# A change to a kernel

A Trainium2 kernel in raw Bass. Each change is traced through the code before it is run; then its result is given, and at the end why.

## The kernel

This version passes the check below. Parts that the changes do not touch are left out, as marked.

~~~python
from contextlib import ExitStack
import numpy as np
import concourse.bass as bass
from concourse import mybir
F32 = mybir.dt.float32
F32R = mybir.dt.float32r
I32 = mybir.dt.int32
ALU = mybir.AluOpType
ACT = mybir.ActivationFunctionType
AX = mybir.AxisListType
P = 128
B, S, D = 8, 512, 256
# ... lines 13 to 23 left out
class Stage:
    before = None
    def __init__(self, nc, ctx, tag):
        self.nc, self.ctx, self.tag, self.sems = nc, ctx, tag, []
        self.old, Stage.before = Stage.before, self
# ... lines 29 to 33 left out
    def clear_old(self, pool):
        if self.old is not None:
            for sem in self.old.sems:
                pool.sem_clear(sem)
    def sb(self, name, shape, dt=F32):
        return self.ctx.enter_context(self.nc.sbuf_tensor(f"{self.tag}_{name}", shape, dt))
    def ps(self, name, shape=(P, BANK), dt=F32):
        return self.ctx.enter_context(self.nc.psum_tensor(f"{self.tag}_{name}", list(shape), dt))
    def sem(self, name):
        sem = self.held.enter_context(self.nc.semaphore(f"{self.tag}_{name}"))
        self.sems.append(sem)
        return sem
    def dge_sem(self, name):
        return self.nc.alloc_semaphore(f"{self.tag}_{name}")
class Chain:
    def __init__(self, eng, sem):
        self.eng, self.sem, self.n = eng, sem, 0
# ... lines 51 to 58 left out
def recurrent_layers(nc, xT, gate_w, cols, h_out):
    with ExitStack() as ctx:
        st = Stage(nc, ctx, "rec")
# ... lines 62 to 70 left out
        R = st.sb("R", shape)
        I = st.sb("I", shape)
# ... lines 73 to 129 left out
        def _(pool):
# ... lines 131 to 135 left out
            def conv_start(u):
# ... lines 137 to 144 left out
                for c in range(DC):
                    nc.gpsimd.tensor_scalar(XC[u % 2][:, c], H[:, c, GB * g:GB * (g + 1), PAD:], CV[:, l, c, TAPS - 1:TAPS],
                                            CV[:, l, c, COL_CONV_B:COL_CONV_B + 1], ALU.mult, ALU.add).then_inc(s_conv0, 1)
# ... lines 148 to 273 left out
        def _(dve):
            own = Chain(dve, s_dve)
            def conv(u):
                l, g = where(u)
                dve.wait_ge(s_conv0, DC * (u + 1))
                for tap in range(TAPS - 1):
                    if tap:
                        dve.wait_ge(s_dve, own.n)
                    for c in range(DC):
                        ins = nc.vector.scalar_tensor_tensor(
                            out=XC[u % 2][:, c], in0=H[:, c, GB * g:GB * (g + 1), PAD - 3 + tap:PAD - 3 + tap + S],
                            scalar=CV[:, l, c, tap:tap + 1], in1=XC[u % 2][:, c], op0=ALU.mult, op1=ALU.add)
# ... lines 286 to 290 left out
            def decay(u):
# ... lines 292 to 300 left out
                for c in range(DC):
                    for b in range(GB):
                        scan = nc.vector.tensor_tensor_scan(M[:, c, b, 1:], LA[:, c, b], floor[:], 0.0, ALU.add, ALU.max)
# ... lines 304 to 306 left out
            def state(u):
# ... lines 308 to 313 left out
                for c in range(DC):
                    for b in range(GB):
                        scan = nc.vector.tensor_tensor_scan(HS[u % 2][:, c, b], RT[u % 2][:, c, b], IX[u % 2][:, c, b],
                                                            0.0, ALU.mult, ALU.add)
# ... lines 318 to 339 left out
QT = 4
GROUPS = TILES // QT
T_LAG = 3
def join(nc, tag, x, ys, out, ident, *, yT=None, rms_w=None, affine=None, outT=None, router=None, logits=None, bufs=GROUPS):
    N = bufs
    with ExitStack() as ctx:
        st = Stage(nc, ctx, tag)
        X = [st.sb(f"X{k}", [P, QT, D]) for k in range(N)]
        Y = [st.sb(f"Y{k}", [P, QT, D]) for k in range(N)]
# ... lines 349 to 367 left out
        if router is not None:
            E = router.shape[1]
# ... lines 370 to 379 left out
        s_y = st.sem("y_ready")
# ... lines 381 to 400 left out
        def _(sp):
            def load(q):
# ... lines 403 to 411 left out
                if ys is not None:
                    for dst, y in zip((Y, Y2)[0:len(ys)] if len(ys) > 1 else (Y,), ys):
# ... lines 414 to 428 left out
            for q in range(GROUPS):
# ... lines 430 to 432 left out
                sp.dma_start(tokens(out, q), Y[q % N][:]).then_inc(s_st[q % N], 16)
# ... lines 434 to 442 left out
        def _(pool):
            for k, value in enumerate((LN_EPS, RMS_EPS, affine[0] if affine is not None else LN_EPS)):
                nc.gpsimd.memset(eps[:, k:k + 1], value).then_inc(s_eps, 1)
            st.clear_old(pool)
            if affine is not None:
                pool.wait_ge(s_w, 16 * weights)
                for q in range(GROUPS):
                    pool.wait_ge(s_x[q % N], loads * (q // N + 1))
                    nc.gpsimd.tensor_tensor(X[q % N][:], X[q % N][:], WB[:, 1:2].to_broadcast([P, QT, D]), ALU.add).then_inc(s_xb, 1)
            if ys is not None and len(ys) > 1:
                for q in range(GROUPS):
                    pool.wait_ge(s_x[q % N], loads * (q // N + 1))
                    nc.gpsimd.tensor_tensor(Y[q % N][:], Y[q % N][:], Y2[q % N][:], ALU.add).then_inc(s_y2, 1)
        @block.tensor
        def _(pe):
            def y_transposes(q):
                pe.wait_ge(s_yt_in[q % 2], 16 * (q // 2 + 1))
                for pair in range(QT // 2):
                    n = QT // 2 * q + pair
                    if n >= QT:
                        pe.wait_ge(s_y, 2 * (n - QT + 1))
# ... lines 464 to 469 left out
            def z_transposes(q):
                pe.wait_ge(s_z, QT * (q + 1))
                for c in range(DC):
                    if q >= 1:
                        pe.wait_ge(s_zc, DC * (q - 1) + c + 1)
                    for j in range(QT):
                        mm = nc.tensor.transpose(z_ps[c][:, j * P:(j + 1) * P], Y[q % N][:, j, c * P:(c + 1) * P], ident[:])
# ... lines 477 to 537 left out
        def _(dve):
# ... lines 539 to 552 left out
            def y_moments(q):
# ... lines 554 to 556 left out
                moments(Y[q % N], stats1, mv1, q, s_mv1)
            def add(q):
# ... lines 559 to 564 left out
                if rms_w is not None:
# ... lines 566 to 570 left out
                    for j in range(QT):
                        n = QT // 2 * q + j // 2
                        nc.vector.scalar_tensor_tensor(out=Y[k][:, j], in0=y_ps[n % QT][:, (j % 2) * D:(j % 2 + 1) * D],
                                                       scalar=rstd1[:, k, j], in1=WB[:, 0], op0=ALU.mult, op1=ALU.mult).then_inc(s_y, 1)
                    dve.wait_ge(s_y, QT * (q + 1))
                if affine is not None:
                    dve.wait_ge(s_mv1, q + 1)
                    dve.wait_ge(s_rstd1, q + 1)
                    for j in range(QT):
                        own.n += 1
                        nc.vector.tensor_scalar(Y[k][:, j], Y[k][:, j], mv1[:, k, j, 0:1], rstd1[:, k, j],
                                                ALU.subtract, ALU.mult).then_inc(s_dve, 1)
                    dve.wait_ge(s_dve, own.n)
                    own.after(nc.vector.tensor_tensor(Y[k][:], Y[k][:], WB[:, 0:1].to_broadcast([P, QT, D]), ALU.mult))
                    dve.wait_ge(s_xb, q + 1)
                nc.vector.tensor_tensor(Y[k][:], X[k][:], Y[k][:], ALU.add).then_inc(s_sum, 1)
                dve.wait_ge(s_sum, q + 1)
                moments(Y[k], stats, mv, q, s_mv)
            def normalise(q):
# ... lines 590 to 592 left out
                for j in range(QT):
                    nc.vector.tensor_scalar(Y[k][:, j], Y[k][:, j], mv[:, k, j, 0:1], rstd[:, k, j],
# ... lines 595 to 597 left out
            for step in range(GROUPS + 2):
                if affine is not None and step < GROUPS:
                    y_moments(step)
                if 0 <= step - 1 < GROUPS:
                    add(step - 1)
# ... lines 603 to 616 left out
SLOTS_AT_ONCE = 4
def slot_tiles(experts, choices):
    most = (T * choices - experts) // P + experts
    return -(-most // SLOTS_AT_ONCE) * SLOTS_AT_ONCE
# ... lines 621 to 633 left out
def route(nc, tag, E, K, C, logits, bias, comb_out, TOK, TE, background=(), zeroed=()):
    NT = slot_tiles(E, K)
    CAP = T // E
    with ExitStack() as ctx:
        st = Stage(nc, ctx, tag)
# ... lines 639 to 642 left out
        OH = [st.sb(f"OH{k}", big) for k in range(K)]
# ... lines 644 to 654 left out
        thr = st.sb("thr", [P, E], I32)
        if K == 1:
            bits = st.sb("bits", [P, 3, E], I32)
            cand = st.sb("cand", [P, 3, E], I32)
# ... lines 659 to 661 left out
        pick = st.sb("pick", [P, E], I32)
# ... lines 663 to 667 left out
        SI = st.sb("SI", [P, K, TILES], I32)
        LO_I = st.sb("LO_I", [P, K, TILES], I32)
        HI_I = st.sb("HI_I", [P, K, TILES], I32)
        LO = st.sb("LO", [P, K, TILES])
        HI = st.sb("HI", [P, K, TILES])
        SF = st.sb("SF", [P, K, TILES])
        TEF = st.sb("TEF", [1, NT, E])
        TES = st.sb("TES", [1, NT])
        AB = st.sb("AB", [P, NT])
        LOH = [st.sb(f"LOH{h}", [P, SLOTS_AT_ONCE, P]) for h in range(2)]
        HOH = [st.sb(f"HOH{h}", [P, SLOTS_AT_ONCE, NT]) for h in range(2)]
# ... lines 679 to 700 left out
        TURNS = TILES * K // SLOTS_AT_ONCE
# ... lines 702 to 719 left out
        def _(pool):
# ... lines 721 to 729 left out
            st.clear_old(pool)
# ... lines 731 to 735 left out
        def _(pe):
# ... lines 737 to 746 left out
            if K == 1:
                with pe.Fori(0, BITS // 2) as i:
# ... lines 749 to 755 left out
            def fill(g, half, first=False, last=False):
                pe.wait_ge(s_oh, g + 1)
                for r in range(SLOTS_AT_ONCE):
                    pe.wait_ge(s_loh, g * SLOTS_AT_ONCE + (r + 1))
                    nc.tensor.matmul(tok_ps[:, 0:NT], LOH[half][:, r], HOH[half][:, r],
                                     start=first and r == 0, stop=last and r == SLOTS_AT_ONCE - 1).then_inc(s_free, 1)
            for g in range(2):
                fill(g, g, first=g == 0)
            with pe.Fori(1, TURNS // 2 - 1) as h:
# ... lines 765 to 769 left out
        def _(dve):
# ... lines 771 to 779 left out
            def rank_of(out):
                after(v.tensor_tensor_scan(flat(A2), flat(KEEP), tot_ps[:, 0:E * TILES], 0.0, ALU.mult, ALU.add))
                after(v.tensor_tensor(flat(out), flat(A2), tot_ps[:, 0:E * TILES], ALU.subtract))
                after(v.tensor_tensor(flat(out), flat(out), rank_ps[:, 0:E * TILES], ALU.add))
# ... lines 784 to 790 left out
            if bias is not None:
                dve.wait_ge(s_b, 16)
                after(v.tensor_tensor(LB[:], logits[:], BI[:].unsqueeze(1).to_broadcast([P, TILES, E]), ALU.add))
# ... lines 794 to 799 left out
            after(v.tensor_reduce(m1[:], LB[:], AX.X, ALU.add))
            after(v.reciprocal(m2[:], m1[:]))
            after(v.tensor_tensor(PR[:], LB[:].rearrange("p j e -> p e j"), over_e(m2[:]), ALU.mult))
            if K == 1:
# ... lines 804 to 806 left out
                with dve.Fori(0, BITS // 2) as i:
# ... lines 808 to 813 left out
                    v.tensor_reduce(cnt3[:], A3[:], AX.X, ALU.add).then_inc(s_mask, 1)
# ... lines 815 to 817 left out
                    v.tensor_reduce(need[:], need3[:].rearrange("p c e -> p e c"), AX.X, ALU.add).then_inc(s_dve, 1)
                    dve.wait_ge(s_dve, i * 7 + (n0 + 4))
                    v.tensor_tensor(pick[:], need[:], bits[:, 0], ALU.mult).then_inc(s_dve, 1)
                    dve.wait_ge(s_dve, i * 7 + (n0 + 5))
                    v.tensor_tensor(thr[:], thr[:], pick[:], ALU.bitwise_or).then_inc(s_dve, 1)
                    v.tensor_scalar(bits[:], bits[:], 2, None, ALU.logical_shift_right).then_inc(s_dve, 1)
                    dve.wait_ge(s_dve, i * 7 + (n0 + 7))
                own.n += BITS // 2 * 7
                step[0] = BITS // 2
                after(v.tensor_tensor(SEL[:], PR[:], over_j(thr[:].bitcast(F32)), ALU.is_gt))
                counted(v.tensor_reduce(cnt[:], SEL[:], AX.X, ALU.add))
                after(v.tensor_scalar(need[:], cnt_ps[:, 0:E], -1.0, float(CAP), ALU.mult, ALU.add))
                counted(v.tensor_tensor(A[:], PR[:], over_j(thr[:].bitcast(F32)), ALU.is_equal))
                rank_of(RANK)
                after(v.tensor_tensor(RANK[:], RANK[:], over_j(need[:]), ALU.is_lt))
                after(v.tensor_tensor(RANK[:], RANK[:], A[:], ALU.mult))
                after(v.tensor_tensor(SEL[:], SEL[:], RANK[:], ALU.add))
                after(v.tensor_reduce(m1[:], SEL[:].rearrange("p e j -> p j e"), AX.X, ALU.max))
                after(v.tensor_scalar(m2[:], m1[:], -1.0, 1.0, ALU.mult, ALU.add))
                after(v.tensor_tensor(SEL[:], SEL[:], over_e(m2[:]), ALU.max))
                after(v.tensor_tensor(V[:], PR[:], SEL[:], ALU.mult))
                after(v.scalar_tensor_tensor(out=flat(V), in0=flat(SEL), scalar=-1.0, in1=flat(V), op0=ALU.add, op1=ALU.add))
                best(V, OH[0])
                counted(v.tensor_copy(SEL[:], OH[0][:]))
                v.tensor_tensor(CB[:].rearrange("p j e -> p e j"), OH[0][:], PR[:], ALU.mult).then_inc(s_comb, 1)
            else:
                after(v.tensor_copy(V[:], PR[:]))
                for k in range(K):
                    best(V, OH[k])
                    after(v.scalar_tensor_tensor(out=flat(V), in0=flat(OH[k]), scalar=-2.0, in1=flat(V), op0=ALU.mult, op1=ALU.add))
                after(v.tensor_tensor(A[:], OH[0][:], OH[1][:], ALU.add))
                for k in range(2, K - 1):
                    after(v.tensor_tensor(A[:], A[:], OH[k][:], ALU.add))
                counted(v.tensor_tensor(SEL[:], A[:], OH[K - 1][:], ALU.add))
                after(v.tensor_tensor(CB[:].rearrange("p j e -> p e j"), SEL[:], PR[:], ALU.mult))
                after(v.tensor_reduce(m1[:], CB[:], AX.X, ALU.add))
                after(v.reciprocal(m2[:], m1[:]))
                v.tensor_tensor(CB[:], CB[:], m2[:].unsqueeze(2).to_broadcast([P, TILES, E]), ALU.mult).then_inc(s_comb, 1)
            rank_of(RANK)
            after(v.tensor_scalar(pick[:], A2[:, :, TILES - 1], float(P - 1), None, ALU.add))
            after(v.tensor_scalar(pick[:], pick[:], 7, None, ALU.arith_shift_right))
            after(v.tensor_copy(ntile[:], pick[:]))
            after(v.tensor_tensor_scan(cumt[:], onesE[:], ntile[:], 0.0, ALU.mult, ALU.add))
            after(v.tensor_tensor(base[:], cumt[:], ntile[:], ALU.subtract))
            after(v.tensor_scalar(base[:], base[:], float(P), None, ALU.mult))
            after(v.tensor_tensor(RANK[:], RANK[:], over_j(base[:]), ALU.add))
            for k in range(K):
                after(v.tensor_tensor(A[:], RANK[:], OH[k][:], ALU.mult))
                after(v.tensor_reduce(SF[:, k], A[:].rearrange("p e j -> p j e"), AX.X, ALU.add))
            after(v.tensor_copy(SI[:], SF[:]))
            after(v.tensor_scalar(LO_I[:], SI[:], P - 1, None, ALU.bitwise_and))
            after(v.tensor_scalar(HI_I[:], SI[:], 7, None, ALU.arith_shift_right))
            after(v.tensor_copy(HI[:], HI_I[:]))
            after(v.tensor_copy(LO[:], LO_I[:]))
            after(v.tensor_tensor(TEF[:], cumt[0:1].unsqueeze(1).to_broadcast([1, NT, E]),
                                  C["iota"][0:1, 0:NT].unsqueeze(2).to_broadcast([1, NT, E]), ALU.is_le))
            after(v.tensor_reduce(TES[:], TEF[:], AX.X, ALU.add))
            after(v.tensor_scalar(TE[:], TES[:], float(E - 1), None, ALU.min))
            def one_hots(g, half):
                if not isinstance(g, int) or g >= 2:
                    dve.wait_ge(s_free, SLOTS_AT_ONCE * (g - 1))
                hi = HI[:, 0, bass.ds(g * SLOTS_AT_ONCE, SLOTS_AT_ONCE)].unsqueeze(2) if K == 1 else HI[:, :, bass.ds(g, 1)]
                wide = [P, SLOTS_AT_ONCE, NT]
                v.tensor_tensor(HOH[half][:], C["iota"][:, 0:NT].unsqueeze(1).to_broadcast(wide), hi.to_broadcast(wide),
                                ALU.is_equal).then_inc(s_oh, 1)
                for r in range(SLOTS_AT_ONCE):
                    k, j = (0, bass.ds(g * SLOTS_AT_ONCE + r, 1)) if K == 1 else (r, bass.ds(g, 1))
                    v.tensor_scalar(LOH[half][:, r], C["iota"][:, 0:P], LO[:, k, j], C["token"][:, j],
                                    ALU.is_equal, ALU.mult).then_inc(s_loh, 1)
            for g in range(2):
                one_hots(g, g)
            with dve.Fori(1, TURNS // 2) as h:
                for half in range(2):
                    one_hots(h * 2 + half, half)
            dve.wait_ge(s_free, TURNS * SLOTS_AT_ONCE)
            after(v.tensor_scalar(AB[:], tok_ps[:, 0:NT], 0.0, float(2 * T), ALU.is_equal, ALU.mult))
            after(v.scalar_tensor_tensor(out=TOK[:], in0=tok_ps[:, 0:NT], scalar=-1.0, in1=AB[:], op0=ALU.add, op1=ALU.add))
F = 512
FC = F // P
W_EXPERT = DC * F
def wait(eng, sem, value):
    if not isinstance(value, int) or value > 0:
# ... lines 900 to 910 stand in the diff
        HT = [st.sb(f"HT{r}", [P, FC, P]) for r in range(2)]
        Y = [st.sb(f"Y{r}", [P, D]) for r in range(R)]
        if biases is not None:
            B1 = st.sb("B1", [P, E * F])
            B2 = st.sb("B2", [P, E * D])
        xt_ps = [st.ps(f"xt_ps{r}", (P, D)) for r in range(2)]
        h_ps = [st.ps(f"h_ps{r}") for r in range(2)]
        ht_ps = [st.ps(f"ht_ps{r}") for r in range(2)]
# ... lines 919 to 926 stand in the diff
        s_h_mm = st.sem("hidden_product")
        s_hb = st.sem("hidden_biased")
        s_h = st.sem("gelu_ready")
        s_ht_mm = st.sem("hidden_transposed")
        s_ht = st.sem("hidden_transpose_copied")
        s_y_mm = st.sem("out_product")
        s_yb = st.sem("out_biased")
        s_y = st.sem("rows_ready")
        s_sc = [st.dge_sem(f"rows_scattered{k}") for k in range(2)]
        block = ctx.enter_context(nc.Block())
        def scattered(g, r):
            return g * (R // 2) + r // 2
        @block.sync
        def _(sp):
            if biases is not None:
                sp.dma_start(B1[:], biases[0].rearrange("e f -> (e f)").partition_broadcast(P)).then_inc(s_bias, 16)
                sp.dma_start(B2[:], biases[1].rearrange("e f -> (e f)").partition_broadcast(P)).then_inc(s_bias, 16)
        @block.gpsimd
        def _(pool):
            last_token = nc.gpsimd.alloc_register(f"{tag}_last_token")
# ... lines 947 to 984 stand in the diff
        def _(pe):
            def x_transposes(n, r, lap):
                pe.wait_ge(s_xg[r], (lap + 1) * 16)
                wait(pe, s_xt, n - 1)
                for c in range(DC):
                    mm = nc.tensor.transpose(xt_ps[r % 2][:, c * P:(c + 1) * P], XG[r][:, c * P:(c + 1) * P], ident[:])
                mm.then_inc(s_xt_mm, 1)
            def expert_of(n):
                return pe.value_load(TE[0:1, bass.ds(n, 1)], min_val=0, max_val=E - 1)
            def hidden(n, r, e):
                pe.wait_ge(s_xt, n + 1)
                wait(pe, s_h, n - 1)
                for c in range(DC):
                    mm = nc.tensor.matmul(h_ps[r % 2][:], XT[r % 2][:, c], W1[:, bass.ds(e * W_EXPERT + c * F, F)],
                                          start=(c == 0), stop=(c == DC - 1))
                mm.then_inc(s_h_mm, 1)
            def hidden_transposes(n, r):
                pe.wait_ge(s_h, n + 1)
                wait(pe, s_ht, n - 1)
                for f in range(FC):
                    mm = nc.tensor.transpose(ht_ps[r % 2][:, f * P:(f + 1) * P], HB[r % 2][:, f * P:(f + 1) * P], ident[:])
                mm.then_inc(s_ht_mm, 1)
            def rows(n, r, e):
                pe.wait_ge(s_ht, n + 1)
                wait(pe, s_y, n - 1)
                for f in range(FC):
                    mm = nc.tensor.matmul(y_ps[r % 2][:], HT[r % 2][:, f], W2[:, bass.ds(e * W_EXPERT + f * D, D)],
                                          start=(f == 0), stop=(f == FC - 1))
                mm.then_inc(s_y_mm, 1)
            for s, n in w_loaded:
                pe.wait_ge(s, n)
            x_transposes(0, 0, 0)
            hidden(0, 0, expert_of(0))
            x_transposes(1, 1, 0)
            def lap(g, last=False):
                e = expert_of(g * R)
                for r in range(R):
                    n = g * R + r
                    if not (last and r == R - 1):
                        e_next = expert_of(n + 1)
                    hidden_transposes(n, r)
                    if not (last and r == R - 1):
                        hidden(n + 1, (r + 1) % R, e_next)
                    if not (last and r >= R - 2):
                        x_transposes(n + 2, (r + 2) % R, g if r < R - 2 else g + 1)
                    rows(n, r, e)
                    e = e_next
            lap(0)
            with pe.Fori(1, NT // R - 1) as g:
                lap(g)
            lap(NT // R - 1, last=True)
        @block.scalar
        def _(act):
            act.preload_act_table_set("gelu_and_others")
            def x_copy(n, r):
                act.wait_ge(s_xt_mm, n + 1)
                wait(act, s_h_mm, n - 1)
                nc.scalar.copy(XT[r % 2][:].rearrange("p c t -> p (c t)"), xt_ps[r % 2][:]).then_inc(s_xt, 1)
            def gelu(n, r):
                if biases is None:
                    act.wait_ge(s_h_mm, n + 1)
                    wait(act, s_ht_mm, n - 1)
                    nc.scalar.activation(HB[r % 2][:], h_ps[r % 2][:], ACT.Gelu).then_inc(s_h, 1)
                else:
                    act.wait_ge(s_hb, n + 1)
                    nc.scalar.activation(HB[r % 2][:], HB[r % 2][:], ACT.Gelu).then_inc(s_h, 1)
            def gate(n, r, g):
                e = act.value_load(TE[0:1, bass.ds(n, 1)], min_val=0, max_val=E - 1)
                if biases is None:
                    act.wait_ge(s_y_mm, n + 1)
                    wait(act, s_sc[r % 2], (scattered(g, r) - 1) * 16)
                    src = y_ps[r % 2]
                else:
                    act.wait_ge(s_yb, n + 1)
                    src = Y[r]
                nc.scalar.activation(Y[r][:], src[:], ACT.Copy, scale=XG[r][:, bass.ds(e + D, 1)]).then_inc(s_y, 1)
            x_copy(0, 0)
            gelu(0, 0)
            x_copy(1, 1)
            def lap(g, last=False):
                for r in range(R):
                    n = g * R + r
                    if not (last and r == R - 1):
                        gelu(n + 1, (r + 1) % R)
                    if not (last and r >= R - 2):
                        x_copy(n + 2, (r + 2) % R)
                    gate(n, r, g)
            lap(0)
            with act.Fori(1, NT // R - 1) as g:
                lap(g)
            lap(NT // R - 1, last=True)
        @block.vector
        def _(dve):
            def hidden_bias(n, r):
                if biases is None:
                    return
                e = dve.value_load(TE[0:1, bass.ds(n, 1)], min_val=0, max_val=E - 1)
                dve.wait_ge(s_h_mm, n + 1)
                wait(dve, s_ht_mm, n - 1)
                nc.vector.tensor_tensor(HB[r % 2][:], h_ps[r % 2][:], B1[:, bass.ds(e * F, F)], ALU.add).then_inc(s_hb, 1)
            def hidden_copy(n, r):
                dve.wait_ge(s_ht_mm, n + 1)
                wait(dve, s_y_mm, n - 1)
                nc.vector.tensor_copy(HT[r % 2][:].rearrange("p f t -> p (f t)"), ht_ps[r % 2][:]).then_inc(s_ht, 1)
            def out_bias(n, r, g):
                if biases is None:
                    return
                e = dve.value_load(TE[0:1, bass.ds(n, 1)], min_val=0, max_val=E - 1)
                dve.wait_ge(s_y_mm, n + 1)
                wait(dve, s_sc[r % 2], (scattered(g, r) - 1) * 16)
                nc.vector.tensor_tensor(Y[r][:], y_ps[r % 2][:], B2[:, bass.ds(e * D, D)], ALU.add).then_inc(s_yb, 1)
            if biases is not None:
                dve.wait_ge(s_bias, 32)
            hidden_bias(0, 0)
            def lap(g, last=False):
                for r in range(R):
                    n = g * R + r
                    hidden_copy(n, r)
                    if not (last and r == R - 1):
                        hidden_bias(n + 1, (r + 1) % R)
                    out_bias(n, r, g)
            lap(0)
            with dve.Fori(1, NT // R - 1) as g:
                lap(g)
            lap(NT // R - 1, last=True)
H = 16
DH = D // H
KC = S // P
SCALE = float(D) ** -0.5
HG = 4
NGROUPS = B * H // HG
VW = DH + 1
REL_A, REL_B = S // H + 8 * (KC - 1), 2 * H - 1
def projections(nc, xT, wq, wk, wv, qk, V):
    with ExitStack() as ctx:
        st = Stage(nc, ctx, "prj")
        W = st.sb("W", [P, 3, DC, D])
        X = [st.sb(f"X{k}", [P, DC, S]) for k in range(2)]
        HI = [st.sb(f"HI{k}", [P, 2, DC, S], F32R) for k in range(2)]
        LO = [st.sb(f"LO{k}", [P, 2, DC, S], F32R) for k in range(2)]
        qk_ps = [st.ps(f"qk_ps{k}") for k in range(4)]
        v_ps = [st.ps(f"v_ps{k}") for k in range(2)]
        s_w = st.sem("weights_loaded")
        s_x = [st.sem(f"x_loaded{k}") for k in range(2)]
        s_qk = st.sem("qk_product")
        s_hi = st.sem("high_ready")
        s_lo = st.sem("low_ready")
        s_vmm = st.sem("v_product")
        s_v = st.sem("v_ready")
        s_st = [st.sem(f"qk_stored{k}") for k in range(2)]
        block = ctx.enter_context(nc.Block())
        NP = 2 * DC
        @block.sync
        def _(sp):
            for m, w in enumerate((wq, wk, wv)):
                sp.dma_start(W[:, m], w.rearrange("(c p) o -> p c o", p=P)).then_inc(s_w, 16)
            def store(b):
                for part, (tile, ready) in enumerate(((HI, s_hi), (LO, s_lo))):
                    sp.wait_ge(ready, NP * (b + 1))
                    for m in range(2):
                        dst = qk[m, part].rearrange("(c p) t -> p c t", p=P)[:, :, b * S:(b + 1) * S]
                        sp.dma_start(dst, tile[b % 2][:, m].bitcast(F32)).then_inc(s_st[b % 2], 16)
            for b in range(B):
                if b >= 2:
                    sp.wait_ge(s_qk, NP * (b - 1))
                    sp.wait_ge(s_vmm, 2 * (b - 1))
                sp.dma_start(X[b % 2][:], xT.rearrange("(c p) t -> p c t", p=P)[:, :, b * S:(b + 1) * S]).then_inc(s_x[b % 2], 16)
                if b >= 1:
                    store(b - 1)
            store(B - 1)
            for k in range(2):
                sp.wait_ge(s_st[k], 64 * B // 2)
        @block.gpsimd
        def _(pool):
            nc.gpsimd.memset(V[:, :, :, DH:VW], 1.0)
            st.clear_old(pool)
        @block.tensor
        def _(pe):
            pe.wait_ge(s_w, 48)
            for b in range(B):
                pe.wait_ge(s_x[b % 2], 16 * (b // 2 + 1))
                for m in range(2):
                    for o in range(DC):
                        n = m * DC + o
                        if b >= 1:
                            pe.wait_ge(s_lo, NP * (b - 1) + n + 1)
                            pe.wait_ge(s_hi, NP * (b - 1) + n + 1)
                        for c in range(DC):
                            mm = nc.tensor.matmul(qk_ps[n][:], W[:, m, c, o * P:(o + 1) * P], X[b % 2][:, c],
                                                  start=(c == 0), stop=(c == DC - 1))
                        mm.then_inc(s_qk, 1)
                for half in range(2):
                    if b >= 1:
# ... lines 1178 to 1206 left out
def relative_part(nc, rel, V, ident, out, background=()):
    with ExitStack() as ctx:
        st = Stage(nc, ctx, "rel")
# ... lines 1210 to 1232 left out
        def _(pool):
            for dst, src, loaded in background:
                pool.dma_start(dst, src).then_inc(loaded, 16)
            st.clear_old(pool)
# ... lines 1237 to 1274 left out
STACKS = 3
# ... lines 1276 to 1278 left out
def attention(nc, qk, V, ident, rel_out, out):
    with ExitStack() as ctx:
        st = Stage(nc, ctx, "att")
        Q = [st.sb(f"Q{k}", [P, HG, S], F32R) for k in range(STACKS)]
        K = [st.sb(f"K{k}", [P, HG, S], F32R) for k in range(STACKS)]
# ... lines 1284 to 1305 left out
        s_mr = [st.dge_sem(f"maxima_stacked{k}") for k in range(STACKS)]
# ... lines 1307 to 1313 left out
        s_st = [st.dge_sem(f"stored{k}") for k in range(2)]
# ... lines 1315 to 1318 left out
        def load(eng, n):
# ... lines 1320 to 1325 left out
            for i, (pq, pk) in enumerate(((0, 0), (1, 0), (0, 1))):
                eng.dma_start(Q[k][i * DH:(i + 1) * DH].bitcast(F32), rows(0, pq)).then_inc(s_ld[k], 16)
                eng.dma_start(K[k][i * DH:(i + 1) * DH].bitcast(F32), rows(1, pk)).then_inc(s_ld[k], 16)
# ... lines 1329 to 1344 left out
        def _(pool):
            k = STACKS - 1
            nc.gpsimd.memset(K[k][:].bitcast(F32), 0.0).then_inc(s_zero[k], 1)
# ... lines 1348 to 1350 left out
            nc.gpsimd.memset(K[k][32:64].bitcast(F32), -1.0).then_inc(s_set[k], 1)
# ... lines 1352 to 1363 left out
            st.clear_old(pool)
# ... lines 1365 to 1367 left out
        def _(pe):
            def scores(i, qc):
# ... lines 1370 to 1376 left out
                nc.tensor.matmul(s_ps[m % 2][:], Q[k][:, h, qc * P:(qc + 1) * P], K[k][:, h],
# ... lines 1378 to 1385 left out
            def scores_T(i, half):
# ... lines 1387 to 1393 left out
                for j in range(2):
                    kc = 2 * half + j
                    mm = nc.tensor.matmul(st_ps[half][:, j * BANK:(j + 1) * BANK], K[k][:, h, kc * P:(kc + 1) * P],
# ... lines 1397 to 1470 left out
        def _(dve):
# ... lines 1472 to 1484 left out
            def close(n):
# ... lines 1486 to 1493 left out
                nc.vector.tensor_tensor(o, o, TMP[n % 2][:].rearrange("p k h d -> p k (h d)"), ALU.add).then_inc(s_o, 1)
            for k in range(STACKS - 1):
                nc.vector.memset(K[k][:].bitcast(F32), 0.0).then_inc(s_zero[k], 1)
                nc.vector.memset(Q[k][:].bitcast(F32), 0.0).then_inc(s_set[k], 1)
                dve.wait_ge(s_zero[k], 1)
                nc.vector.memset(K[k][32:64].bitcast(F32), -1.0).then_inc(s_set[k], 1)
# ... lines 1500 to 1527 left out
def two_layers(nc, xT, x, gate_w, cols, norm_out_w, wg0, w1_0, w2_0, wq, wk, wv, rel, gamma, beta,
# ... lines 1529 to 1542 left out
    Stage.before = None
# ... lines 1544 to 1546 left out
    with ExitStack() as ctx:
        def sb(c, name, shape, dt=F32):
            return c.enter_context(nc.sbuf_tensor(name, shape, dt))
# ... lines 1550 to 1553 left out
        TOK = sb(ctx, "TOK", [P, NT1], I32)
        TE = sb(ctx, "TE", [1, NT1], I32)
# ... lines 1556 to 1558 left out
        with ExitStack() as layer:
# ... lines 1560 to 1562 left out
            route(nc, "r0", E0, 1, C, logits, None, x1[:, D:], TOK[:, 0:NT0], TE[:, 0:NT0],
                  expert_loads(W1, W2, w1_0, w2_0, E0, s_w0))
            experts(nc, "f0", E0, 1, x1, TOK, TE, W1, W2, [(s_w0, 32 * E0)], ident, [moe0])
# ... lines 1566 to 1573 left out
        with ExitStack() as layer:
# ... lines 1575 to 1577 left out
            route(nc, "r1", E1, K1, C, logits, router_b, x3[:, D:], TOK, TE,
                  expert_loads(None, W2, w1_1, w2_1, E1, s_w1), moe1)
        experts(nc, "f1", E1, K1, x3, TOK, TE, W1, W2, [(s_w1, 32 * E1)], ident, moe1, (b1, b2))
# ... lines 1581 to 1617 left out
~~~

## The check

Each version is built for the chip and then run in the instruction-level simulator with its race detector on. The run must end, and the outputs must be finite and agree with the reference within bounds. A version can fail by a data race, a semaphore race, a deadlock, NaN or inf, wrong values, a read of memory that it has not written, or a refusal by the build. The simulator fills memory that was never written with NaN and refuses most reads of bytes that still belong to an earlier tile.

## Change 1, to the kernel above

~~~diff
--- before.py
+++ after.py
@@ -900,11 +900,9 @@
         eng.wait_ge(sem, value)
 def experts(nc, tag, E, K, xe, TOK, TE, W1, W2, w_loaded, ident, outs, biases=None):
     NT = slot_tiles(E, K)
-    R = SLOTS_AT_ONCE
+    R = 2 * SLOTS_AT_ONCE
     with ExitStack() as ctx:
         st = Stage(nc, ctx, tag)
-        IDG = [st.sb(f"IDG{r}", [P, 1], I32) for r in range(R)]
-        IDS = [st.sb(f"IDS{r}", [P, 1], I32) for r in range(R)]
         XG = [st.sb(f"XG{r}", [P, D + E]) for r in range(R)]
         XT = [st.sb(f"XT{r}", [P, DC, P]) for r in range(2)]
         HB = [st.sb(f"HB{r}", [P, F]) for r in range(2)]
@@ -919,8 +917,6 @@
         y_ps = [st.ps(f"y_ps{r}", (P, D)) for r in range(2)]
         s_zero = st.sem("zeroed")
         s_bias = st.sem("biases_loaded")
-        s_idg = st.sem("gather_index_ready")
-        s_ids = st.sem("scatter_index_ready")
         s_xg = [st.dge_sem(f"gathered{r}") for r in range(R)]
         s_xt_mm = st.sem("x_transposed")
         s_xt = st.sem("x_transpose_copied")
@@ -947,38 +943,31 @@
             nc.gpsimd.reg_mov(last_token, T - 1)
             def settle():
                 nc.gpsimd.reg_alu(last_token, last_token, T - 1, ALU.bitwise_and)
-            def gather(n, r):
-                nc.gpsimd.tensor_copy(IDG[r][:], TOK[:, bass.ds(n, 1)]).then_inc(s_idg, 1)
-                pool.wait_ge(s_idg, n + 1)
+            def gather(n):
+                if n >= R:
+                    pool.wait_ge(s_y, n - R + 1)
                 settle()
-                nc.gpsimd.indirect_dma_start(out=XG[r][:], out_offset=None, in_=xe,
-                                             in_offset=bass.IndirectOffsetOnAxis(ap=IDG[r][:], axis=0),
-                                             bounds_check=last_token, oob_is_err=False).then_inc(s_xg[r], 16)
-            def scatter(n, r, g):
-                if K > 1:
-                    wait(pool, s_sc[r % 2], scattered(g, r) * 16)
-                nc.gpsimd.tensor_copy(IDS[r][:], TOK[:, bass.ds(n, 1)]).then_inc(s_ids, 1)
-                pool.wait_ge(s_ids, n + 1)
+                nc.gpsimd.indirect_dma_start(out=XG[n % R][:], out_offset=None, in_=xe,
+                                             in_offset=bass.IndirectOffsetOnAxis(ap=TOK[:, n:n + 1], axis=0),
+                                             bounds_check=last_token, oob_is_err=False).then_inc(s_xg[n % R], 16)
+            def scatter(n):
+                if K > 1 and n >= 2:
+                    pool.wait_ge(s_sc[n % 2], 16 * (n // 2))
                 pool.wait_ge(s_y, n + 1)
                 settle()
-                nc.gpsimd.indirect_dma_start(out=outs[r % len(outs)], out_offset=bass.IndirectOffsetOnAxis(ap=IDS[r][:], axis=0),
-                                             in_=Y[r][:], in_offset=None, bounds_check=last_token, oob_is_err=False,
-                                             compute_op=ALU.add if K > 1 else ALU.bypass).then_inc(s_sc[r % 2], 16)
+                nc.gpsimd.indirect_dma_start(out=outs[n % len(outs)], out_offset=bass.IndirectOffsetOnAxis(ap=TOK[:, n:n + 1], axis=0),
+                                             in_=Y[n % R][:], in_offset=None, bounds_check=last_token, oob_is_err=False,
+                                             compute_op=ALU.add if K > 1 else ALU.bypass).then_inc(s_sc[n % 2], 16)
             for r in range(R):
                 nc.gpsimd.memset(XG[r][:], 0.0).then_inc(s_zero, 1)
             pool.wait_ge(s_zero, R)
-            for r in range(R):
-                gather(r, r)
+            for n in range(R):
+                gather(n)
             st.clear_old(pool)
-            def lap(g, more=True):
-                for r in range(R):
-                    scatter(g * R + r, r, g)
-                    if more:
-                        gather(g * R + (r + R), r)
-            lap(0)
-            with pool.Fori(1, NT // R - 1) as g:
-                lap(g)
-            lap(NT // R - 1, more=False)
+            for n in range(NT):
+                scatter(n)
+                if n + R < NT:
+                    gather(n + R)
             for k in range(2):
                 pool.wait_ge(s_sc[k], 16 * NT // 2)
         @block.tensor
~~~

### Trace

1. Hunks in order.
 - `R` goes from `SLOTS_AT_ONCE` (4) to 8. It sizes `XG`, `Y` and `s_xg`, and sets the lap length on PE, ACT and DVE. `IDG` and `IDS` go.
 - `s_idg` and `s_ids` go; four more `s_xg` semaphores come.
 - The Pool body is unrolled in Python over `NT`. Index operands become `TOK[:, n:n+1]`, `gather` waits on `s_y`, and slots are `n % R` while scatter parity is `n % 2`.

2. Does every engine cover the same tiles? Pool now does `for n in range(NT)`. PE, ACT and DVE do `lap(0)`, a Fori from 1 to `NT // R - 1`, and `lap(NT // R - 1, last=True)`, which is `8 * (NT // 8)` tiles. `slot_tiles` rounds to 4 only, so `NT` must also be a multiple of 8. If it were not, Pool would wait for an `s_y` that never comes.
 `T` is 8·512 = 4096. For K=1, `most = (4096 - E)//128 + E = 31 + E`: E=8 gives 39→40, E=16 gives 47→48, and E=4 gives 35→36.
 For K>1, `HI[:, :, bass.ds(g, 1)]` broadcast to `[P, 4, NT]` and `LO[:, r, ...]` for r in 0..3 force K=4. Then `most = 127 + E`: E=8 gives 135→136 (17 laps), E=16 gives 143→144 (18 laps).
 The slice `tot_ps[:, 0:E * TILES]` with 32 tiles suggests E of at most 16 within one bank. E0 and E1 stand in lines left out. The usual counts 8 and 16 divide; E0=4 would hang. This remains a conditional risk.

3. Laps at NT=40: `lap(0)` covers 0..7, Fori 1..3 covers 8..31, and the last lap covers 32..39. On PE, `x_transposes(n + 2, (r + 2) % R, g if r < R - 2 else g + 1)`: at n=5, r=5 it handles tile 7 in slot 7, lap 0, wait 16. At n=6 it handles tile 8 in slot 0, lap 1, wait 32. In the last lap r=6 and 7 skip the transposes and r=7 skips `hidden`. The two-deep slots use `r % 2`, which equals `n % 2` since 8 is even. The counts close.

4. Gather slot reuse. `gather(8)` waits `s_y >= 1`, so ACT's gate 0 has read `XG[0]`. That gate waits for `s_y_mm` 1 or `s_yb` 1, which follow PE's transpose of tile 0 through `s_xt`, `s_h` and `s_ht`. Both readers of the slot are therefore finished. In the middle, `gather(20)` waits for 13 and refills slot 4 after tile 12. The last, `gather(39)`, waits for 32. Each `s_xg` has one gather in flight: tile 8's is issued only after PE passed the wait of 16 for tile 0. The Trainium skill's DMA page asks for one semaphore per in-flight slot, and that holds here.

5. Can the deeper ring deadlock? Pool issues gathers 0..7, then scatter 0, gather 8, scatter 1, and so on. Scatter 0 needs `s_y` 1. PE reaches rows 0 after transposes of tiles 0, 1 and 2, all gathered already. For scatter n, PE may need tile n+2, whose gather came six steps earlier. No cycle, given step 2.

6. `Y` reuse. `Y[r]` for tile n held tile n-8. The gate, or `out_bias`, waits `s_sc[r % 2]` at `(scattered(g, r) - 1) * 16`, with `scattered = g * 4 + r // 2 = n // 2`. At n=8 that is 48: scatters 0, 2 and 4 of even parity, while scatter 0 is what is needed. At n=39 it is 288, or 18 scatters of odd parity through 35, while 31 is needed.
 Could a younger scatter's partial increments fill the count? For K=4, `scatter` waits `16 * (n // 2)`, so one per parity is in flight and the count is exact. For K=1, scatters 4 and 6 may both be in flight when the gate of tile 8 waits for 48. The skill's DMA page warns that two DMAs sharing a semaphore can satisfy a wait early. The wait value and sharing are unchanged, but that alone proves nothing about the bytes. The overwritten slot is now two same-parity scatters older than the one counted, so the margin grows; formal ordering still depends on how the increments are credited. No new exposure is introduced.

7. Accumulate order for K=4: scatter 2 waits `s_sc[0] >= 16`, scatter 3 waits `s_sc[1] >= 16`, and scatter 135 waits `16 * 67`. Old value: `scattered(g, r) * 16`, the same `n // 2`. `outs[n % len(outs)]` equals the old `r % len(outs)` when the length divides 4; the length of `moe1` is left out, but a length of 2 is consistent with the alternation of `s_sc`.

8. Who writes the indices? `TOK` is I32 `[P, NT1]` in SBUF, and route's DVE writes it with `out=TOK[:]` before the expert stage, in an earlier block. The former Pool copy read the same bytes at the same stage position. Now the DMA reads a `[P, 1]` column directly, with a static start of 4n bytes, aligned. The register-offset slice that the copies served is gone. The next writer of `TOK` is route r1; Pool ends f0 by waiting for all scatters, and every gather was awaited by PE. The removed `s_idg` and `s_ids` waits guarded only the removed copies.

9. First fill: eight memsets post `s_zero` to 8, then `pool.wait_ge(s_zero, R)` with R=8. Rows skipped by the bounds check then hold zeros or earlier finite rows, in all eight slots. `settle()` stays ahead of each DMA. `clear_old` stays after the first gathers and clears the previous stage only.

10. Space. Growth is four `XG` of `(256 + E) * 4` bytes and four `Y` of 1024: at E=16, 4352 + 4096 = 8448 bytes, less the eight small index tiles. Rough residents at E=16: W1 and W2 at 64 KiB each if sized for 16, `B1` 32, `B2` 16, `XG` 8.5, `Y` 8, `XT` 2, `HB` 4, `HT` 4, about 202.5 KiB plus constants, against roughly 208 usable in the skill's SBUF page. At E=8 it is far lower. E and the shapes of W1 and W2 are left out, so the total cannot be formed; it stays a modest risk. PSUM is unchanged.

11. Semaphores and registers. The stage gives up two and takes four `alloc_semaphore` ones, in two calls; the grand total is left out. `value_load` calls per lap double on ACT and DVE (DVE with biases: 16 per lap body) and go from 5 to 9 on PE. Whether their registers are released is not printed, so a build refusal cannot be excluded.

12. Weighing. Buffer ownership, counts and operands close. The open points are `NT` divisible by 8 (a hang if E0 is 4), SBUF room at E=16, and registers, none established by printed lines. The riskiest new access is the gather into `XG[n % R]`, closed by `pool.wait_ge(s_y, n - R + 1)`. The forecast is a pass.

Verdict before the run: it passes the check (chance of passing: 72 in 100).

### Result

The version failed with a semaphore race.

~~~text
SemaphoreRace: Activation (I-18149) waits for semaphore $204 f0_rows_scattered0 >= 16, which can be met by Pool (I-3041) (incremented it to 16) and also by Pool (I-3053) (incremented it to 32): on hardware the wait may pass after either.
~~~

## Trying a fix

Activation's wait is gate 4 of f0: `scattered(0, 4) - 1` is 1, so 16 on `s_sc[0]`. I-3041, which brings 16, is scatter 0, and I-3053, which brings 32, is scatter 2. With `K` at 1 Pool never waits for `s_sc` between them, and +1s from engines finished with both can stand for missing ones of scatter 0. Formerly `x_transposes(4)`, ahead of `rows(2)`, needed gather 4, queued behind scatter 0, so scatter 2 likely followed scatter 0's completion. `R = 2 * SLOTS_AT_ONCE` puts gather 4 in the first fill and cuts that chain; step 6 denied new exposure. Scatter 2 must follow scatter 0's full count. The guard in `scatter` supplies this for every tile and both parities.

~~~diff
--- before.py
+++ after.py
@@ -952,5 +952,5 @@
                                              bounds_check=last_token, oob_is_err=False).then_inc(s_xg[n % R], 16)
             def scatter(n):
-                if K > 1 and n >= 2:
+                if n >= 2:
                     pool.wait_ge(s_sc[n % 2], 16 * (n // 2))
                 pool.wait_ge(s_y, n + 1)
~~~

Scatter n now starts only after all n // 2 earlier scatters of its parity have landed, so each uncounted increment follows those that a `gate` or `out_bias` wait counts. Scatter 2 waits for 16, scatter 39 for 304. Scatter n - 2 is already issued and needs nothing later from Pool, so no cycle arises. The eight-slot ring and direct indices stay. Hidden risks are an `NT` not divisible by 8 and a later fault in f1; both seem modest. Chance of passing: 84 in 100.

The patched version passed the check.

The run confirms that waiting for scatter n - 2 whatever `K` is removes the race; it was not run on a chip. The fault is cured with more order than needed: same-parity scatters no longer overlap at `K` 1, as they likely did not before change 1. "Scatter 2 must follow scatter 0's full count" is too strong, since a semaphore per `Y` slot, awaited in `gate` and `out_bias`, could serve. In f0, scatter 39 exists only if `NT` is at least 40, which left-out lines decide.

## Why change 1 failed

An increment that a wait did not count is safe if it is ordered after the wait or after the counted increments, and races only if ordered after neither. The message shows the check judging this. Before the change, the refill of a reused slot, queued behind that slot's scatter, likely gave the order.

On a chip the named wait passing early is harmless, since `Y[4]` has no earlier user. For later gates, the awaited gather n follows scatter n-8; the DMA page's strongly ordered increments likely cover reuse, though how an indirect DMA is split over engines is not stated. Not run.

The trace in hindsight. Step 6 is the failing step. It started at n=8 and wrote that "No new exposure is introduced". It had seen that K=1 scatters share a semaphore in flight and cited the warning, yet judged mainly whether `Y` bytes were safe. The check also judges the wait itself, and the first positive wait comes at n=4.

It did not ask what had ordered the two scatters before, or whether that order still held. Step 5 listed the new order, gathers 0..7 and then scatter 0, without joining it to the wait. Step 12 carries the error on: it says that the counts close and leaves this wait out of its open points.

The other open points settle: the patched version also uses R=8 and passed, so the divisibility of `NT` in step 2, the space in step 10 and the registers in step 11 did not stop it.

To carry over. When a ring is deepened, find what ordered the DMAs that share a semaphore, since a longer first fill can remove it. For each wait on that semaphore, beginning at the first positive value, check that every increment it does not count is ordered after the wait or after the increments it counts, even where the guarded bytes are safe.
